# A change to a kernel

A Trainium2 kernel in raw Bass. Each change is traced through the code before it is run; then its result is given, and at the end why.

## The inputs

From the reference program:

~~~python
kernel_name = 'mk_lm_tower_d1_tok_ids512_r4_daef56'
~~~

The reference program's inputs, by name, type and shape:

~~~text
x: int32 [16, 256]
fside_BS_position: float32 [16, 256]
L0_tok_embeddings: float32 [3072, 128]
L0_tok_centers: float32 [3072]
L0_tok_log_variances: float32 [3072]
L0_attn_W_DQ: float32 [128, 64]
L0_attn_W_UQ: float32 [64, 256]
L0_attn_W_QR: float32 [64, 256]
L0_attn_W_DKV: float32 [128, 128]
L0_attn_W_UK: float32 [128, 64]
L0_attn_W_UV: float32 [128, 128]
L0_attn_W_KR: float32 [128, 64]
L0_attn_W_VR: float32 [128, 512]
L0_attn_W_O: float32 [512, 128]
L0_attn_q_ln_w: float32 [64]
L0_attn_kv_ln_w: float32 [128]
L0_attn_q_head_norm_w: float32 [64]
L0_attn_k_head_norm_w: float32 [64]
L0_ffn_w1: float32 [64, 128, 256]
L0_ffn_b1: float32 [64, 256]
L0_ffn_w2: float32 [64, 256, 128]
L0_ffn_b2: float32 [64, 128]
L0_ffn_router_w: float32 [128, 64]
L0_ffn_router_b: float32 [64]
~~~

## The kernel

This version passes the check below. Parts that the changes do not touch are left out, as marked.

~~~python
from contextlib import ExitStack
import numpy as np
import concourse.bass as bass
from concourse import mybir
F32 = mybir.dt.float32
F32R = mybir.dt.float32r
I32 = mybir.dt.int32
ACT = mybir.ActivationFunctionType
ALU = mybir.AluOpType
AX = mybir.AxisListType
P = 128
BATCH, SEQ, DIM = 16, 256, 128
TOKENS = BATCH * SEQ
TILES = TOKENS // P
# ... lines 15 to 18 left out
HEADS, KV, HD, DN, DR = 8, 2, 64, 32, 32
GROUP = HEADS // KV
LQ, LKV = 64, 128
# ... lines 22 to 35 left out
C_Q, C_KV, C_KR, C_COLS = 0, LQ, LQ + LKV, LQ + LKV + KV * DR + DIM
C_RES = C_COLS - DIM
NH = HEADS + KV
def after(eng, sem, value):
    if not isinstance(value, int) or value > 0:
        eng.wait_ge(sem, value)
def hold(eng, sem, value):
    eng.wait_ge(sem, value)
    if not isinstance(value, int):
        eng.nop(nofuse=True)
def chained(eng, sem, done):
    count = [done]
    def link(instruction):
        instruction.then_inc(sem, 1)
        count[0] = count[0] + 1
        hold(eng, sem, count[0])
    return link
def in_pairs(eng, step, n, body=2):
    for t in range(body):
        step(t, t)
    with eng.Fori(1, n // body) as i:
        for b in range(body):
            step(i * body + b, b)
def in_range(t, n):
    return not isinstance(t, int) or 0 <= t < n
# ... lines 61 to 67 left out
        ident = keep("ident", [P, P])
        ones_row = keep("ones_row", [1, P])
        pair_ident = keep("pair_ident", [P, EXPERTS])
        mv = keep("mv", [P, TILES, 2])
# ... lines 72 to 103 left out
                qk = mid.enter_context(nc.sbuf_tensor("qk", [P, TILES, NH, HD], F32))
                v_all = mid.enter_context(nc.sbuf_tensor("v_all", [P, TILES, KV * HD], F32))
                ss = mid.enter_context(nc.sbuf_tensor("ss", [P, TILES, 2], F32))
                hs = mid.enter_context(nc.sbuf_tensor("hs", [P, TILES, NH], F32))
                with ExitStack() as first:
                    c_raw = first.enter_context(nc.sbuf_tensor("c_raw", [P, TILES, C_COLS], F32))
# ... lines 110 to 119 left out
def load_attention(sp, w, loaded, w_dq, w_uq, w_qr, w_dkv, w_uk, w_uv, w_kr, w_vr, w_o, q_ln, kv_ln, q_hn, k_hn,
# ... lines 121 to 125 left out
    half = DR // 2
# ... lines 127 to 144 left out
    for c in range(2):
        at = slice(c * half, (c + 1) * half)
# ... lines 147 to 150 left out
    def sb(name, shape):
        return ctx.enter_context(nc.sbuf_tensor(name, shape, F32))
# ... lines 153 to 161 left out
def setup(nc, tok, pos, centers, logvar, emb, e, ident, pair_ident, ones_row, causal, npos):
    with ExitStack() as ctx:
        def sb(name, shape, dt=F32):
            return ctx.enter_context(nc.sbuf_tensor(name, shape, dt))
        def sem(name):
            return ctx.enter_context(nc.semaphore(name))
# ... lines 168 to 178 left out
        block = ctx.enter_context(nc.Block(name="setup"))
        @block.sync
        def _(sp):
            sp.dma_start(tok_rows[:], tok.rearrange("b (t p) -> (b t) p", p=P)).then_inc(rows_in, 16)
            sp.dma_start(pos_rows[:], pos.rearrange("b (t p) -> (b t) p", p=P)).then_inc(rows_in, 16)
            for to, row in ((e["cent"], centers), (e["neg_prec"], logvar)):
                sp.dma_start(to[:], row.rearrange("(a n) -> a n", a=1).broadcast_to([P, CENTERS])
                             ).then_inc(e["loads"], 16)
            sp.dma_start(e["table"][:], emb.rearrange("(c p) d -> p c d", p=P)).then_inc(e["loads"], 16)
        @block.gpsimd
        def _(pool):
            pool.memset(ident[:], 0.0).then_inc(zeroed, 1)
            pool.memset(causal[:], 0.0).then_inc(zeroed, 1)
            pool.memset(ones_row[:], 1.0).then_inc(zeroed, 1)
            pool.memset(pair_ident[:], 0.0).then_inc(zeroed, 1)
            pool.wait_ge(zeroed, 4)
            pool.affine_select(out=ident[:], in_=ident[:], compare_op=ALU.not_equal, fill=1.0, base=0,
                               pattern=[[-1, P]], channel_multiplier=1).then_inc(masks, 1)
            pool.affine_select(out=pair_ident[:], in_=pair_ident[:], compare_op=ALU.not_equal, fill=1.0, base=0,
                               pattern=[[-1, EXPERTS]], channel_multiplier=1).then_inc(masks, 1)
            pool.wait_ge(masks, 2)
            pool.affine_select(out=pair_ident[:], in_=pair_ident[:], compare_op=ALU.not_equal, fill=1.0,
                               base=-EXPERTS, pattern=[[-1, EXPERTS]], channel_multiplier=1).then_inc(masks, 1)
            pool.affine_select(out=causal[:], in_=causal[:], compare_op=ALU.is_ge, fill=MASKED, base=0,
                               pattern=[[-1, P]], channel_multiplier=1).then_inc(masks, 1)
        @block.vector
        def _(dve):
            dve.wait_ge(rows_in, 32)
            dve.tensor_copy(tok_f[:], tok_rows[:]).then_inc(posf, 1)
            dve.wait_ge(posf, 1)
            dve.scalar_tensor_tensor(out=abs_rows[:], in0=tok_f[:], scalar=CHR_JUMP, in1=pos_rows[:],
                                     op0=ALU.mult, op1=ALU.add).then_inc(abs_ready, 1)
            dve.wait_ge(pos_t, 1)
            dve.tensor_scalar(npos[:], ps_pos[:, 0:TILES], -1.0, None, ALU.mult)
        @block.tensor
        def _(pe):
            pe.wait_ge(masks, 4)
            pe.wait_ge(abs_ready, 1)
            pe.transpose(ps_pos[:, 0:TILES], abs_rows[:], ident[0:TILES, 0:TILES]).then_inc(pos_t, 1)
def embed(nc, e, h, ident, npos, mv, flag, general, load_weights):
# ... lines 219 to 222 left out
    with ExitStack() as ctx:
        def sb(name, shape, dt=F32):
            return ctx.enter_context(nc.sbuf_tensor(kind + name, shape, dt))
        def sem(name):
            return ctx.enter_context(nc.semaphore(kind + name))
# ... lines 228 to 237 left out
        stats = sb("stats", [P, 6])
        mvt = sb("mvt", [P, 2])
# ... lines 240 to 249 left out
        turned = sem("turned")
# ... lines 251 to 255 left out
        block = ctx.enter_context(nc.Block(name=kind + "embed"))
# ... lines 257 to 262 left out
        if load_weights is not None:
            @block.sync
            def _(sp):
                load_weights(sp)
        @block.scalar
        def _(act):
# ... lines 269 to 276 left out
            def copy_out(t):
                if in_range(t, TILES):
                    for k in range(PARTS):
                        act.wait_ge(turned, t * PARTS + (k + 1))
                        after(act, product, t)
                        act.activation(gauss_t[:, k], ps_t[k][:], ACT.Copy).then_inc(copied, 1)
            def step(t, r):
                square(t, r)
                exponential(t - 1, (r - 1) % RING)
                copy_out(t - 3)
            def body(act):
                if not general:
                    act.wait_ge(e["loads"], 48)
                    act.activation(neg_prec[:], neg_prec[:], ACT.Exp, scale=-1.0).then_inc(prec_exp, 1)
# ... lines 291 to 295 left out
        def _(pool):
            def step(t, r):
                pool.wait_ge(squared, t + 1)
                pool.tensor_tensor(z[:, r, :], z[:, r, :], neg_prec[:], ALU.mult).then_inc(z_ready, 1)
            def body(pool):
                if not general:
                    pool.wait_ge(prec, 1)
                in_pairs(pool, step, TILES, RING)
            engine_program(pool, body)
        @block.vector
        def _(dve):
            def quick_select(t, r):
                link = chained(dve, sel_step, t * 6)
# ... lines 309 to 322 left out
                dve.scalar_tensor_tensor(out=gauss[:, r, :], in0=z[:, r, :], scalar=top_b[:, TOPK - 9:TOPK - 8],
                                         in1=gauss[:, r, :], op0=ALU.is_ge, op1=ALU.mult,
                                         accum_out=wsum[:, r:r + 1]).then_inc(chosen, 1)
            def general_select(t, r):
                link = chained(dve, sel_step, t * 5)
# ... lines 328 to 337 left out
            def finish(t, r):
                if not in_range(t, TILES):
                    return
                link = chained(dve, fin_step, t * 4)
# ... lines 342 to 347 left out
                dve.tensor_copy(mv[:, t, :], mvt[:]).then_inc(tile_done, 1)
                hold(dve, tile_done, t + 1)
            def step(t, r):
                (general_select if general else quick_select)(t, r)
                finish(t - 2, (r - 2) % RING)
            def body(dve):
                if not general:
                    dve.memset(ones_col[:], 1.0).then_inc(flag_step, 1)
                    dve.wait_ge(prec_exp, 1)
                    dve.tensor_scalar(neg_prec[:], neg_prec[:], -0.5, None, ALU.mult).then_inc(prec, 1)
# ... lines 358 to 360 left out
                if not general:
                    dve.tensor_reduce(doubts[:], doubt[:], AX.X, ALU.max).then_inc(flag_step, 1)
# ... lines 363 to 366 left out
        def _(pe):
            def step(t, r):
                b = r % 2
                pe.wait_ge(chosen, t + 1)
                for k in range(PARTS):
                    after(pe, copied, (t - 1) * PARTS + (k + 1))
                    for c in range(PC):
                        at = (k * PC + c) * P
                        last = pe.transpose(ps_t[k][:, c, :], gauss[:, r, at:at + P], ident[:])
                    last.then_inc(turned, 1)
                after(pe, tile_done, t - 1)
                for k in range(PARTS):
                    pe.wait_ge(copied, t * PARTS + (k + 1))
                    for c in range(PC):
                        last = pe.matmul(ps_h[:, b, 0:DIM], gauss_t[:, k, c, :], table[:, k * PC + c, :],
                                         start=(k == 0 and c == 0), stop=(k == PARTS - 1 and c == PC - 1))
                last.then_inc(product, 1)
# ... lines 384 to 391 left out
def project(nc, h, ident, w, w_loaded, mv, rstd, c_raw, ss):
    with ExitStack() as ctx:
        def sb(name, shape, dt=F32):
            return ctx.enter_context(nc.sbuf_tensor(name, shape, dt))
        def sem(name):
            return ctx.enter_context(nc.semaphore(name))
        vr_t = sb("vr_t", [P, GROUP, DIM])
        ps_vr = ctx.enter_context(nc.psum_tensor("ps_vr", [P, GROUP, P], F32))
        ps_m = ctx.enter_context(nc.psum_tensor("ps_m", [P, 512], F32))
# ... lines 401 to 410 left out
        ps_c = ctx.enter_context(nc.psum_tensor("ps_c", [P, 2, 512], F32))
# ... lines 412 to 414 left out
        normed = sem("normed")
        turned = sem("p_turned")
# ... lines 417 to 420 left out
        block = ctx.enter_context(nc.Block(name="project"))
        @block.scalar
        def _(act):
            act.wait_ge(var_eps, 1)
            act.activation(root[:], shifted[:], ACT.Sqrt).then_inc(rooted, 1)
            def latents(t, b):
                act.wait_ge(projected, t + 1)
                act.activation(c_raw[:, t, :], ps_c[:, b, 0:C_COLS], ACT.Copy).then_inc(c_copied, 1)
                act.wait_ge(c_copied, t + 1)
                after(act, squared, t)
                act.activation(junk[:, C_Q:C_KV], c_raw[:, t, C_Q:C_KV], ACT.Square, accum_out=ss[:, t, 0:1])
                act.activation(junk[:, C_KV:C_KR], c_raw[:, t, C_KV:C_KR], ACT.Square, accum_out=ss[:, t, 1:2]
                               ).then_inc(squared, 1)
            def step(t, b):
                act.wait_ge(turned, t + 1)
                act.activation(x_t[:, b, :], ps_x[:, b, 0:P], ACT.Copy).then_inc(x_copied, 1)
                if not isinstance(t, int) or t >= 1:
                    latents(t - 1, 1 - b)
            in_pairs(act, step, TILES)
            latents(TILES - 1, 1)
        @block.vector
        def _(dve):
            dve.tensor_scalar(shifted[:], mv[:, :, 1], LN_EPS, None, ALU.add).then_inc(var_eps, 1)
            dve.wait_ge(w_loaded, 16 * LOADS_OF_ATTENTION)
            dve.tensor_scalar(w["q"][:], w["q_in"][:], w["qln"][:, 0:1], None, ALU.mult)
            dve.tensor_scalar(w["kv"][:], w["kv_in"][:], w["kvln"][:, 0:1], None, ALU.mult)
            dve.scalar_tensor_tensor(out=w["k_scale"][:], in0=w["hn"][:, 0:1], scalar=float(HD) ** -0.5,
                                     in1=w["hn"][:, 1:2], op0=ALU.mult, op1=ALU.mult)
# ... lines 449 to 453 left out
            dve.reciprocal(rstd[:], root[:]).then_inc(rstd_ready, 1)
            dve.wait_ge(rstd_ready, 1)
            def add_residual(t):
                dve.wait_ge(c_copied, t + 1)
                dve.tensor_tensor(h[:, t, :], h[:, t, :], c_raw[:, t, C_RES:C_COLS], ALU.add)
            def step(t, b):
                after(dve, turned, t - 1)
                dve.tensor_scalar(xn[:, b, :], h[:, t, :], mv[:, t, 0:1], rstd[:, bass.ds(t, 1)], ALU.subtract,
                                  ALU.mult).then_inc(normed, 1)
                if not isinstance(t, int) or t >= 2:
                    add_residual(t - 2)
            in_pairs(dve, step, TILES)
            add_residual(TILES - 2)
            add_residual(TILES - 1)
        @block.tensor
        def _(pe):
            pe.wait_ge(w_loaded, 16 * LOADS_OF_ATTENTION)
            for j in range(GROUP):
                last = pe.transpose(ps_vr[:, j, :], w["vr_in"][:, j].rearrange("k g d -> k (g d)"), ident[:])
            last.then_inc(vr_turned, 1)
            pe.wait_ge(vr_copied, 1)
            for j in range(GROUP):
                last = pe.matmul(ps_m[:, 0:DIM], vr_t[:, j, :], w["out"][:, j, :], start=(j == 0),
                                 stop=(j == GROUP - 1))
            last.then_inc(m_ready, 1)
            pe.wait_ge(w_ready, 1)
            def product(t, b):
                pe.wait_ge(x_copied, t + 1)
                after(pe, c_copied, t - 1)
                pe.matmul(ps_c[:, b, 0:C_COLS], x_t[:, b, :], w["latent"][:], start=True, stop=True
                          ).then_inc(projected, 1)
            def step(t, b):
                pe.wait_ge(normed, t + 1)
                after(pe, x_copied, t - 1)
                pe.transpose(ps_x[:, b, 0:P], xn[:, b, :], ident[:]).then_inc(turned, 1)
                if not isinstance(t, int) or t >= 1:
                    product(t - 1, 1 - b)
            in_pairs(pe, step, TILES)
            product(TILES - 1, 1)
def heads(nc, ident, w_q, w_kv, cos2, sin2, c_raw, ss, qk, v_all, hs):
    with ExitStack() as ctx:
        def sb(name, shape, dt=F32):
            return ctx.enter_context(nc.sbuf_tensor(name, shape, dt))
        def sem(name):
            return ctx.enter_context(nc.semaphore(name))
        mean_sq = sb("mean_sq", [P, 2, TILES])
        root = sb("h_root", [P, 2, TILES])
        rms = sb("rms", [P, 2, TILES])
        cn = sb("cn", [P, 2, LQ + LKV])
# ... lines 503 to 509 stand in the diff
        mean_ready = sem("mean_ready")
        rooted = sem("h_rooted")
        rms_ready = sem("rms_ready")
        normed = sem("c_normed")
        turned = sem("c_turned")
        c_copied = sem("ct_copied")
# ... lines 516 to 521 stand in the diff
        def _(act):
            act.wait_ge(mean_ready, 2)
            act.activation(root[:], mean_sq[:], ACT.Sqrt).then_inc(rooted, 1)
            def copy_out(t, b):
                act.wait_ge(projected, t + 1)
                act.activation(qk[:, t, 0:HEADS, :], ps_q[:, b, :].rearrange("p (n d) -> p n d", d=HD), ACT.Copy)
                act.activation(qk[:, t, HEADS:NH, 0:DN], ps_kv[:, b, 0:KV * DN].rearrange("p (n d) -> p n d", d=DN),
                               ACT.Copy)
                act.activation(v_all[:, t, :], ps_kv[:, b, KV * DN:KV * (DN + HD)], ACT.Copy)
                act.activation(qk[:, t, HEADS:NH, DN:HD], c_raw[:, t, C_KR:C_RES].rearrange("p (n d) -> p n d", d=DR),
                               ACT.Copy).then_inc(out_copied, 1)
            def step(t, b):
                act.wait_ge(turned, t + 1)
                act.activation(c_t[0:LQ, b, 0:P], ps_ct[0:LQ, b, 0:P], ACT.Copy)
                act.activation(c_t[:, b, P:2 * P], ps_ct[:, b, P:2 * P], ACT.Copy).then_inc(c_copied, 1)
                if not isinstance(t, int) or t >= 1:
                    copy_out(t - 1, 1 - b)
            in_pairs(act, step, TILES)
            copy_out(TILES - 1, 1)
        @block.vector
        def _(dve):
            for k, n in enumerate((LQ, LKV)):
                dve.tensor_scalar(mean_sq[:, k, :], ss[:, :, k], 1.0 / n, RMS_EPS, ALU.mult, ALU.add
                                  ).then_inc(mean_ready, 1)
# ... lines 546 to 574 stand in the diff
                pe.wait_ge(c_copied, t + 1)
                after(pe, out_copied, t - 1)
                pe.matmul(ps_q[:, b, :], c_t[0:LQ, b, 0:P], w_q[:].rearrange("k j g d -> k (j g d)"), start=True,
                          stop=True)
                pe.matmul(ps_kv[:, b, 0:KV * (DN + HD)], c_t[:, b, P:2 * P], w_kv[:], start=True, stop=True
                          ).then_inc(projected, 1)
            def step(t, b):
                pe.wait_ge(normed, t + 1)
                if not isinstance(t, int) or t >= 2:
                    hold(pe, c_copied, t - 1)
                pe.transpose(ps_ct[0:LQ, b, 0:P], cn[:, b, 0:LQ], ident[:])
                pe.transpose(ps_ct[:, b, P:2 * P], cn[:, b, LQ:], ident[:]).then_inc(turned, 1)
                if not isinstance(t, int) or t >= 1:
                    product(t - 1, 1 - b)
            in_pairs(pe, step, TILES)
            product(TILES - 1, 1)
def attend(nc, h, ident, causal, w_out, k_scale, qk, v_all, hs, mv):
    UNITS = 2 * BATCH
    with ExitStack() as ctx:
        def sb(name, shape, dt=F32):
            return ctx.enter_context(nc.sbuf_tensor(name, shape, dt))
        def sem(name):
            return ctx.enter_context(nc.semaphore(name))
        mean_sq = sb("a_mean_sq", [P, TILES, NH])
# ... lines 599 to 611 stand in the diff
        ps_s = ctx.enter_context(nc.psum_tensor("ps_s", [P, HEADS, SEQ], F32))
        ps_p = ctx.enter_context(nc.psum_tensor("ps_p", [P, HEADS, P], F32))
        ps_qy = ctx.enter_context(nc.psum_tensor("ps_qy", [P, GROUP, P], F32))
        ps_ko = ctx.enter_context(nc.psum_tensor("ps_ko", [P, GROUP, P], F32))
        mean_ready = sem("a_mean_ready")
        rooted = sem("a_rooted")
        rms_ready = sem("a_rms_ready")
        qk_normed = sem("qk_normed")
        qk_turned = sem("qk_turned")
        qk_copied = sem("qk_copied")
        scored = sem("scored")
        masked = sem("masked")
# ... lines 624 to 630 stand in the diff
        o_copied = sem("o_copied")
        y_ready = sem("y_ready")
        y_added = sem("y_added")
        mv_step = sem("mv_step")
        block = ctx.enter_context(nc.Block(name="attend"))
# ... lines 636 to 804 stand in the diff
            return ctx.enter_context(nc.sbuf_tensor(name, shape, dt))
        def sem(name):
            return ctx.enter_context(nc.semaphore(name))
        rw = sb("rw", [P, EXPERTS])
        rb = sb("rb", [1, EXPERTS])
        shifted = sb("r_shifted", [P, TILES])
        root = sb("r_root", [P, TILES])
        xn = sb("r_xn", [P, 2, DIM])
        x_s = sb("x_s", [P, 2, P])
        neg_max = sb("r_neg_max", [P, 2, 1])
        e1 = sb("e1", [P, 2, EXPERTS])
        s1 = sb("s1", [P, 2, 1])
        r1 = sb("r1", [P, 2, 1])
        neg_r1 = sb("neg_r1", [P, 2, 1])
        neg_p = sb("neg_p", [P, 2, EXPERTS])
        left = sb("left", [P, EXPERTS])
        low = sb("low", [P, 8])
        e2 = sb("e2", [P, 2, EXPERTS])
        top = sb("top", [P, EXPERTS])
        s2 = sb("s2", [P, 1])
        r2 = sb("r2", [P, 1])
        c_hi = sb("c_hi", [P, EXPERTS], F32R)
        c_pair = sb("c_pair", [P, 2, 2 * EXPERTS])
        ps_x = ctx.enter_context(nc.psum_tensor("r_ps_x", [P, 2, 512], F32))
        ps_l = ctx.enter_context(nc.psum_tensor("ps_l", [P, 2, 512], F32))
        ps_c = ctx.enter_context(nc.psum_tensor("r_ps_c", [P, 2, 512], F32))
# ... lines 831 to 834 left out
        normed = sem("r_normed")
        turned = sem("r_turned")
# ... lines 837 to 840 left out
        max_ready = sem("r_max_ready")
# ... lines 842 to 848 left out
        block = ctx.enter_context(nc.Block(name="route"))
        def cols(t):
            return bass.ds(t * P, P)
        @block.sync
        def _(sp):
            sp.dma_start(rw[:], router_rev).then_inc(loads, 16)
            sp.dma_start(rb[:], router_b_rev.rearrange("(a n) -> a n", a=1)).then_inc(loads, 16)
        @block.scalar
        def _(act):
            act.wait_ge(var_eps, 1)
            act.activation(root[:], shifted[:], ACT.Sqrt).then_inc(rooted, 1)
            def copy_x(t, b):
                act.wait_ge(turned, t + 1)
                after(act, x_used, t - 1)
                act.activation(x_s[:, b, :], ps_x[:, b, 0:P], ACT.Copy).then_inc(x_copied, 1)
                act.activation(x_hi[:, cols(t)], ps_x[:, b, 0:P], ACT.Copy).then_inc(hi_ready, 1)
            def first_exp(t, b):
                act.wait_ge(max_ready, t + 1)
                act.activation(e1[:, b, :], ps_l[:, b, 0:EXPERTS], ACT.Exp, bias=neg_max[:, b, :],
                               accum_out=s1[:, b, :]).then_inc(exp_one, 1)
            def second_exp(t, b):
                act.wait_ge(probs, t + 1)
                act.activation(e2[:, b, :], neg_p[:, b, :], ACT.Exp, bias=neg_r1[:, b, :], scale=-1.0
                               ).then_inc(exp_two, 1)
            def copy_pair(t, b):
                act.wait_ge(pair_turned, t + 1)
                act.activation(comb_t[:, cols(t)], ps_c[:, b, 0:P], ACT.Copy).then_inc(pair_copied, 1)
            def step(t, b):
                copy_x(t, b)
                if not isinstance(t, int) or t >= 2:
                    copy_pair(t - 2, b)
                first_exp(t, b)
                second_exp(t, b)
# ... lines 882 to 885 left out
        def _(pool):
            def step(t, b):
                pool.wait_ge(hi_ready, t + 1)
                pool.tensor_tensor(x_lo[:, cols(t)], x_s[:, b, :], x_hi[:, cols(t)].bitcast(F32), ALU.subtract
                                   ).then_inc(x_used, 1)
            in_pairs(pool, step, TILES)
        @block.vector
        def _(dve):
            dve.tensor_scalar(shifted[:], mv[:, :, 1], LN_EPS, None, ALU.add).then_inc(var_eps, 1)
            dve.wait_ge(rooted, 1)
            dve.reciprocal(rstd[:], root[:]).then_inc(rstd_ready, 1)
            dve.wait_ge(rstd_ready, 1)
            def norm(t, b):
                after(dve, turned, t - 1)
                dve.tensor_scalar(xn[:, b, :], h[:, t, :], mv[:, t, 0:1], rstd[:, bass.ds(t, 1)], ALU.subtract,
                                  ALU.mult).then_inc(normed, 1)
            def probabilities(t, b):
                dve.wait_ge(logits, t + 1)
                dve.tensor_reduce(neg_max[:, b, :], ps_l[:, b, 0:EXPERTS], AX.X, ALU.max, negate=True
                                  ).then_inc(max_ready, 1)
                dve.wait_ge(exp_one, t + 1)
            def choose(t, b):
                link = chained(dve, top_step, t * STEPS)
# ... lines 909 to 930 left out
            STEPS = 1 + 2 * 3 + 1 + 3
            norm(0, 0)
            def step(t, b):
                probabilities(t, b)
                choose(t, b)
# ... lines 936 to 946 left out
        def _(pe):
# ... lines 948 to 953 left out
            def turn_pair(t, b):
                pe.wait_ge(pair_ready, t + 1)
                after(pe, pair_copied, t - 1)
                pe.transpose(ps_c[:, b, 0:P], c_pair[:, b, :], ident[:]).then_inc(pair_turned, 1)
            def step(t, r):
                b = r % 2
                pe.wait_ge(normed, t + 1)
                after(pe, hi_ready, t - 1)
                pe.transpose(ps_x[:, b, 0:P], xn[:, b, :], ident[:]).then_inc(turned, 1)
                logit(t, b)
                if not isinstance(t, int) or t >= 2:
                    turn_pair(t - 2, b)
# ... lines 966 to 968 left out
def experts(nc, h, ident, pair_ident, x_hi, x_lo, comb_t, w1, b1, w2, b2_rev, out):
    LAG = 4
    STEPS = 2 * EXPERTS
    RING = LAG
    BODY = 2 * WRING
    ROUNDS = EXPERTS // WRING
    HC = HIDDEN // P
    with ExitStack() as ctx:
        def sb(name, shape, dt=F32):
            return ctx.enter_context(nc.sbuf_tensor(name, shape, dt))
        def sem(name):
            return ctx.enter_context(nc.semaphore(name))
# ... lines 981 to 995 left out
        ps_h = ctx.enter_context(nc.psum_tensor("f_ps_h", [P, 2, HC, GT], F32))
        ps_c = ctx.enter_context(nc.psum_tensor("f_ps_c", [P, 2, GT], F32))
# ... lines 998 to 1012 left out
        y_added = sem("f_y_added")
        stored = sem("stored")
        block = ctx.enter_context(nc.Block(name="experts"))
        y_tokens = out.rearrange("b s d -> (b s) d").rearrange("(w t p) d -> w p t d", w=SWEEPS, p=P)
        @block.sync
        def _(sp):
# ... lines 1019 to 1025 left out
            def store(w):
                sp.wait_ge(y_added, w + 2)
# ... lines 1028 to 1043 left out
        def _(pool):
# ... lines 1045 to 1063 left out
        def _(act):
            def gelu(S, e, r):
                hold(act, hidden, S + 1)
                for c in range(HC):
                    last = act.activation(act_out[:, r % 2, c, :], ps_h[:, r % 2, c, :], ACT.Gelu,
                                          bias=b1_t[:, c, bass.ds(e, 1)])
# ... lines 1070 to 1091 left out
        def _(dve):
# ... lines 1093 to 1099 left out
            def scale(S, r, reuse):
# ... lines 1101 to 1111 left out
            with dve.Fori(0, SWEEPS) as w:
# ... lines 1113 to 1123 left out
                for g in range(2):
                    dve.wait_ge(y_turned, w * 2 + (g + 1))
                    last = dve.tensor_tensor(y[:, g * GT // P:(g + 1) * GT // P, :],
# ... lines 1127 to 1130 left out
        def _(pe):
            pe.wait_ge(stored, 16)
            for c in range(HC):
                last = pe.transpose(ps_h[:, 0, 0, c * EXPERTS:(c + 1) * EXPERTS], b1_rows[:, c * P:(c + 1) * P],
# ... lines 1135 to 1139 left out
            def first(S, e, w, r, reuse):
# ... lines 1141 to 1146 left out
                for c in range(HC):
                    at = slice(c * P, (c + 1) * P)
                    pe.matmul(ps_h[:, g, c, :], w_hi[:, k, 0, at], x_hi[:, tokens(w, g)], start=True, stop=False)
                    pe.matmul(ps_h[:, g, c, :], w_hi[:, k, 0, at], x_lo[:, tokens(w, g)], start=False, stop=False)
                    last = pe.matmul(ps_h[:, g, c, :], w_lo[:, k, 0, at], x_hi[:, tokens(w, g)], start=False,
                                     stop=True)
                last.then_inc(hidden, 1)
            def second(S, r, last_step):
                g, k, slot = r % 2, r // 2, r % RING
                pe.wait_ge(lo_ready, S + 1)
                for c in range(HC):
                    at = slice(c * P, (c + 1) * P)
                    pe.matmul(ps_y[:, g, :], w_hi[:, k, 1, at], s_hi[:, slot, c, :], start=False, stop=False)
                    pe.matmul(ps_y[:, g, :], w_hi[:, k, 1, at], s_lo[:, slot, c, :], start=False, stop=False)
                    last = pe.matmul(ps_y[:, g, :], w_lo[:, k, 1, at], s_hi[:, slot, c, :], start=False,
                                     stop=last_step and c == HC - 1)
                last.then_inc(summed, 1)
            with pe.Fori(0, SWEEPS) as w:
# ... lines 1165 to 1173 left out
                with pe.Fori(1, STEPS // BODY) as i:
                    for r in range(BODY):
                        at = start + i * BODY
# ... lines 1177 to 1189 left out
    half = DR // 2
    inv_freq = 1.0 / 500000.0 ** (np.arange(0, DR, 2, dtype=np.float32) / DR)
    freqs = np.outer(np.arange(SEQ, dtype=np.float32), inv_freq)
    cos, sin = np.cos(freqs).astype(np.float32), np.sin(freqs).astype(np.float32)
# ... lines 1194 to 1221 left out
~~~

## The check

Each version is built for the chip and then run in the instruction-level simulator with its race detector on. The run must end, and the outputs must be finite and agree with the reference within bounds. A version can fail by a data race, a semaphore race, a deadlock, NaN or inf, wrong values, a read of memory that it has not written, or a refusal by the build. The simulator fills memory that was never written with NaN and refuses most reads of bytes that still belong to an earlier tile.

## Change 1, to the kernel above

~~~diff
--- before.py
+++ after.py
@@ -503,7 +503,7 @@
         c_t = sb("c_t", [P, 2, 2 * P])
         turned_cos = sb("turned_cos", [P, NH, DR])
         turned_sin = sb("turned_sin", [P, NH, DR])
-        sq = sb("sq", [P, NH, HD])
+        sq = sb("sq", [P, 2, NH, HD])
         ps_ct = ctx.enter_context(nc.psum_tensor("ps_ct", [P, 2, 512], F32))
         ps_q = ctx.enter_context(nc.psum_tensor("ps_q", [P, 2, 512], F32))
         ps_kv = ctx.enter_context(nc.psum_tensor("ps_kv", [P, 2, 512], F32))
@@ -516,6 +516,9 @@
         projected = sem("qkv_projected")
         out_copied = sem("qkv_copied")
         rope_step = sem("rope_step")
+        roped = sem("roped")
+        squares = sem("squares")
+        head_sums = sem("head_sums")
         block = ctx.enter_context(nc.Block(name="heads"))
         half = DR // 2
         @block.scalar
@@ -546,29 +549,45 @@
             dve.wait_ge(rooted, 1)
             dve.reciprocal(rms[:], root[:]).then_inc(rms_ready, 1)
             dve.wait_ge(rms_ready, 1)
+            def cn_of(t, b):
+                if in_range(t, TILES):
+                    after(dve, turned, t - 1)
+                    dve.tensor_scalar(cn[:, b, 0:LQ], c_raw[:, t, C_Q:C_KV], rms[:, 0, bass.ds(t, 1)], None, ALU.mult)
+                    dve.tensor_scalar(cn[:, b, LQ:], c_raw[:, t, C_KV:C_KR], rms[:, 1, bass.ds(t, 1)], None, ALU.mult
+                                      ).then_inc(normed, 1)
             def rope(t, b):
-                dve.wait_ge(out_copied, t + 1)
-                link = chained(dve, rope_step, t * 3)
-                x = qk[:, t, :, DN:HD]
-                cos = cos2[:, b:b + 1, :].broadcast_to([P, NH, DR])
-                sin = sin2[:, b:b + 1, :].broadcast_to([P, NH, DR])
-                dve.tensor_tensor(turned_cos[:], x, cos, ALU.mult)
-                dve.tensor_tensor(turned_sin[:, :, 0:half], qk[:, t, :, DN + half:HD], sin[:, :, 0:half], ALU.mult)
-                link(dve.tensor_tensor(turned_sin[:, :, half:DR], qk[:, t, :, DN:DN + half], sin[:, :, half:DR],
-                                       ALU.mult))
-                link(dve.tensor_tensor(x, turned_cos[:], turned_sin[:], ALU.add))
-                link(dve.tensor_tensor(sq[:], qk[:, t], qk[:, t], ALU.mult))
-                dve.tensor_reduce(hs[:, t, :], sq[:], AX.X, ALU.add)
+                if in_range(t, TILES):
+                    dve.wait_ge(out_copied, t + 1)
+                    link = chained(dve, rope_step, t)
+                    x = qk[:, t, :, DN:HD]
+                    cos = cos2[:, b:b + 1, :].broadcast_to([P, NH, DR])
+                    sin = sin2[:, b:b + 1, :].broadcast_to([P, NH, DR])
+                    if not isinstance(t, int) or t >= 1:
+                        hold(dve, roped, t)
+                    dve.tensor_tensor(turned_sin[:, :, 0:half], qk[:, t, :, DN + half:HD], sin[:, :, 0:half],
+                                      ALU.mult)
+                    dve.tensor_tensor(turned_sin[:, :, half:DR], qk[:, t, :, DN:DN + half], sin[:, :, half:DR],
+                                      ALU.mult)
+                    link(dve.tensor_tensor(turned_cos[:], x, cos, ALU.mult))
+                    dve.tensor_tensor(x, turned_cos[:], turned_sin[:], ALU.add).then_inc(roped, 1)
+            def sum_up(t, b):
+                if in_range(t, TILES):
+                    dve.wait_ge(squares, t + 1)
+                    dve.tensor_reduce(hs[:, t, :], sq[:, b], AX.X, ALU.add).then_inc(head_sums, 1)
+            def step(t, r):
+                cn_of(t, r % 2)
+                rope(t - 2, r % 2)
+                sum_up(t - 3, (r - 3) % 2)
+            in_pairs(dve, step, TILES, 4)
+            for t in range(TILES, TILES + 3):
+                step(t, t)
+        @block.gpsimd
+        def _(pool):
             def step(t, b):
-                after(dve, turned, t - 1)
-                dve.tensor_scalar(cn[:, b, 0:LQ], c_raw[:, t, C_Q:C_KV], rms[:, 0, bass.ds(t, 1)], None, ALU.mult)
-                dve.tensor_scalar(cn[:, b, LQ:], c_raw[:, t, C_KV:C_KR], rms[:, 1, bass.ds(t, 1)], None, ALU.mult
-                                  ).then_inc(normed, 1)
-                if not isinstance(t, int) or t >= 2:
-                    rope(t - 2, b)
-            in_pairs(dve, step, TILES)
-            rope(TILES - 2, 0)
-            rope(TILES - 1, 1)
+                pool.wait_ge(roped, t + 1)
+                after(pool, head_sums, t - 1)
+                pool.tensor_tensor(sq[:, b], qk[:, t], qk[:, t], ALU.mult).then_inc(squares, 1)
+            in_pairs(pool, step, TILES)
         @block.tensor
         def _(pe):
             def product(t, b):
@@ -599,13 +618,14 @@
         rms = sb("a_rms", [P, TILES, NH])
         qkn = sb("qkn", [P, 2, NH, HD])
         v_s = sb("v_s", [P, 2, 2, KV * HD])
-        q_t = sb("q_t", [P, GROUP, P])
+        q_t = sb("q_t", [P, 2, GROUP, P])
         k_t = sb("k_t", [P, 2, SEQ])
         sm = sb("sm", [P, 4, HEADS, SEQ])
         neg_max = sb("neg_max", [P, 4, HEADS])
         rowsum = sb("rowsum", [P, 4, HEADS])
         rinv = sb("rinv", [P, 4, HEADS])
         p_t = sb("p_t", [P, 2, HEADS, P])
+        o_n = sb("o_n", [P, GROUP, KV, HD])
         o_t = sb("o_t", [P, GROUP, P])
         stats = sb("a_stats", [P, 6])
         mvt = sb("a_mvt", [P, 2])
@@ -624,7 +644,9 @@
         max_ready = sem("max_ready")
         exp_done = sem("exp_done")
         rinv_ready = sem("rinv_ready")
-        weights_ready = sem("weights_ready")
+        v_ready = sem("v_ready")
+        o_normed = sem("o_normed")
+        o_turned = sem("o_turned")
         p_turned = sem("p_turned")
         p_copied = sem("p_copied")
         mixed = sem("mixed")
@@ -636,169 +658,173 @@
         def blocks_before(u, r):
             whole = u // 2 if isinstance(u, int) else (u - r % 2) // 2
             return whole * 3 + r % 2
+        def all_steps(eng, step):
+            in_pairs(eng, step, UNITS - 4, 4)
+            for u in range(UNITS - 4, UNITS + 3):
+                step(u, u % 4)
         @block.scalar
         def _(act):
             act.wait_ge(mean_ready, 1)
             act.activation(mean_sq[:], mean_sq[:], ACT.Sqrt).then_inc(rooted, 1)
             def copy_qk(u, r):
-                q, s = r % 2, r // 2 % 2
-                act.wait_ge(qk_turned, u + 1)
-                act.activation(q_t[:], ps_qy[:], ACT.Copy)
-                act.activation(k_t[:, s, q * P:(q + 1) * P], ps_ko[:, 0, :], ACT.Copy, scale=k_scale[:, 0:1]
-                               ).then_inc(qk_copied, 1)
+                if in_range(u, UNITS):
+                    q, s = r % 2, r // 2 % 2
+                    act.wait_ge(qk_turned, u + 1)
+                    act.activation(q_t[:, q], ps_qy[:], ACT.Copy)
+                    act.activation(k_t[:, s, q * P:(q + 1) * P], ps_ko[:, 0, :], ACT.Copy, scale=k_scale[:, 0:1]
+                                   ).then_inc(qk_copied, 1)
+            def copy_p(u, r, k):
+                if in_range(u, UNITS):
+                    act.wait_ge(p_turned, blocks_before(u, r) + k + 1)
+                    act.activation(p_t[:, k], ps_p[:], ACT.Copy).then_inc(p_copied, 1)
             def copy_o(u):
-                act.wait_ge(mixed, u + 1)
-                act.activation(o_t[:], ps_ko[:], ACT.Copy).then_inc(o_copied, 1)
+                if in_range(u, UNITS):
+                    act.wait_ge(o_turned, u + 1)
+                    act.activation(o_t[:], ps_qy[:], ACT.Copy).then_inc(o_copied, 1)
             def exps(u, r):
-                keys = (r % 2 + 1) * P
-                act.wait_ge(max_ready, u + 1)
-                for n in range(HEADS):
-                    last = act.activation(sm[:, r, n, 0:keys], sm[:, r, n, 0:keys], ACT.Exp,
-                                          bias=neg_max[:, r, n:n + 1], accum_out=rowsum[:, r, n:n + 1])
-                last.then_inc(exp_done, 1)
+                if in_range(u, UNITS):
+                    keys = (r % 2 + 1) * P
+                    act.wait_ge(max_ready, u + 1)
+                    for n in range(HEADS):
+                        last = act.activation(sm[:, r, n, 0:keys], sm[:, r, n, 0:keys], ACT.Exp,
+                                              bias=neg_max[:, r, n:n + 1], accum_out=rowsum[:, r, n:n + 1])
+                    last.then_inc(exp_done, 1)
             def step(u, r):
-                copy_qk(u, r)
-                if not isinstance(u, int) or u >= 2:
-                    copy_o(u - 2)
-                exps(u, r)
-            in_pairs(act, step, UNITS, 4)
-            copy_o(UNITS - 2)
-            copy_o(UNITS - 1)
+                copy_o(u - 3)
+                copy_p(u - 2, (r - 2) % 4, 0)
+                copy_qk(u + 1, (r + 1) % 4)
+                if r % 2:
+                    copy_p(u - 2, (r - 2) % 4, 1)
+                exps(u - 1, (r - 1) % 4)
+            copy_qk(0, 0)
+            all_steps(act, step)
         @block.gpsimd
         def _(pool):
             pool.wait_ge(rms_ready, 1)
-            def norm_qk(u, r):
+            def step(u, r):
                 q, s = r % 2, r // 2 % 2
                 after(pool, qk_turned, u - 1)
                 pool.tensor_tensor(qkn[:, q], qk[:, u], rms[:, bass.ds(u, 1), :].rearrange("p a n -> p (a n)")
-                                   .unsqueeze(2).broadcast_to([P, NH, HD]), ALU.mult)
+                                   .unsqueeze(2).broadcast_to([P, NH, HD]), ALU.mult).then_inc(qk_normed, 1)
                 after(pool, mixed, u - 2 - q)
-                pool.tensor_copy(v_s[:, s, q, :], v_all[:, u, :]).then_inc(qk_normed, 1)
-            def norm_weights(u, r):
-                keys = (r % 2 + 1) * P
-                pool.wait_ge(rinv_ready, u + 1)
-                pool.tensor_tensor(sm[:, r, :, 0:keys], sm[:, r, :, 0:keys],
-                                   rinv[:, r, :].unsqueeze(2).broadcast_to([P, HEADS, keys]), ALU.mult
-                                   ).then_inc(weights_ready, 1)
-            def step(u, r):
-                norm_qk(u, r)
-                if not isinstance(u, int) or u >= 1:
-                    norm_weights(u - 1, (r - 1) % 4)
+                pool.tensor_copy(v_s[:, s, q, :], v_all[:, u, :]).then_inc(v_ready, 1)
             in_pairs(pool, step, UNITS, 4)
-            norm_weights(UNITS - 1, 3)
         @block.vector
         def _(dve):
             dve.tensor_scalar(mean_sq[:], hs[:], 1.0 / HD, RMS_EPS, ALU.mult, ALU.add).then_inc(mean_ready, 1)
             dve.wait_ge(rooted, 1)
             dve.reciprocal(rms[:], mean_sq[:]).then_inc(rms_ready, 1)
-            def copy_p(u, r, block_count, k):
-                dve.wait_ge(p_turned, block_count + 1)
-                dve.tensor_copy(p_t[:, k], ps_p[:]).then_inc(p_copied, 1)
-            def invert(u, r):
-                dve.wait_ge(exp_done, u + 1)
-                dve.reciprocal(rinv[:, r, :], rowsum[:, r, :]).then_inc(rinv_ready, 1)
+            def add_y(u):
+                if in_range(u, UNITS):
+                    dve.wait_ge(y_ready, u + 1)
+                    dve.tensor_tensor(h[:, u, :], h[:, u, :], ps_ko[:, 0, :], ALU.add).then_inc(y_added, 1)
             def mask(u, r):
-                q = r % 2
-                dve.wait_ge(scored, u + 1)
-                if q:
-                    dve.tensor_copy(sm[:, r, :, 0:P], ps_s[:, :, 0:P])
-                dve.tensor_tensor(sm[:, r, :, q * P:(q + 1) * P], ps_s[:, :, q * P:(q + 1) * P],
-                                  causal[:].unsqueeze(1).broadcast_to([P, HEADS, P]), ALU.add).then_inc(masked, 1)
-                dve.wait_ge(masked, u + 1)
-                dve.tensor_reduce(neg_max[:, r, :], sm[:, r, :, 0:(q + 1) * P], AX.X, ALU.max, negate=True
-                                  ).then_inc(max_ready, 1)
-            def add_y(u):
-                link = chained(dve, mv_step, u * 2)
-                dve.wait_ge(y_ready, u + 1)
-                dve.tensor_tensor(h[:, u, :], h[:, u, :], ps_qy[:, 0, :], ALU.add).then_inc(y_added, 1)
-                hold(dve, y_added, u + 1)
-                link(dve.bn_stats(stats[:], h[:, u, :]))
-                link(dve.bn_aggr(mvt[:], stats[:]))
-                dve.tensor_copy(mv[:, u, :], mvt[:])
+                if in_range(u, UNITS):
+                    q = r % 2
+                    dve.wait_ge(scored, u + 1)
+                    if q:
+                        dve.tensor_copy(sm[:, r, :, 0:P], ps_s[:, :, 0:P])
+                    dve.tensor_tensor(sm[:, r, :, q * P:(q + 1) * P], ps_s[:, :, q * P:(q + 1) * P],
+                                      causal[:].unsqueeze(1).broadcast_to([P, HEADS, P]), ALU.add
+                                      ).then_inc(masked, 1)
+                    dve.wait_ge(masked, u + 1)
+                    dve.tensor_reduce(neg_max[:, r, :], sm[:, r, :, 0:(q + 1) * P], AX.X, ALU.max, negate=True
+                                      ).then_inc(max_ready, 1)
+            def norm_o(u, r):
+                if in_range(u, UNITS):
+                    dve.wait_ge(exp_done, u + 1)
+                    dve.reciprocal(rinv[:, r, :], rowsum[:, r, :]).then_inc(rinv_ready, 1)
+                    hold(dve, rinv_ready, u + 1)
+                    dve.wait_ge(mixed, u + 1)
+                    dve.tensor_tensor(o_n[:].rearrange("p j g d -> p g j d"),
+                                      ps_ko[:].rearrange("p a b -> p (a b)").rearrange("p (g j d) -> p g j d", g=KV,
+                                                                                       j=GROUP),
+                                      rinv[:, r, :].rearrange("p (g j) -> p g j", g=KV).unsqueeze(3)
+                                      .broadcast_to([P, KV, GROUP, HD]), ALU.mult).then_inc(o_normed, 1)
+            def statistics(u):
+                if in_range(u, UNITS):
+                    link = chained(dve, mv_step, u * 3)
+                    hold(dve, y_added, u + 1)
+                    link(dve.bn_stats(stats[:], h[:, u, :]))
+                    link(dve.bn_aggr(mvt[:], stats[:]))
+                    link(dve.tensor_copy(mv[:, u, :], mvt[:]))
             def step(u, r):
-                old = not isinstance(u, int) or u >= 2
-                if old:
-                    first = blocks_before(u - 2, r)
-                    copy_p(u - 2, r, first, 0)
-                if not isinstance(u, int) or u >= 1:
-                    invert(u - 1, (r - 1) % 4)
-                if old and r % 2:
-                    copy_p(u - 2, r, first + 1, 1)
-                mask(u, r)
-                if old:
-                    add_y(u - 2)
-            in_pairs(dve, step, UNITS, 4)
-            copy_p(UNITS - 2, 2, blocks_before(UNITS - 2, 0), 0)
-            invert(UNITS - 1, 3)
-            add_y(UNITS - 2)
-            for k in range(2):
-                copy_p(UNITS - 1, 3, blocks_before(UNITS - 1, 1) + k, k)
-            add_y(UNITS - 1)
+                add_y(u - 3)
+                mask(u - 1, (r - 1) % 4)
+                statistics(u - 3)
+                norm_o(u - 2, (r - 2) % 4)
+            all_steps(dve, step)
         @block.tensor
         def _(pe):
-            def turn_p(u, r, count, k):
-                if k == 0:
-                    pe.wait_ge(weights_ready, u + 1)
-                after(pe, p_copied, count)
-                for n in range(HEADS):
-                    last = pe.transpose(ps_p[:, n, :], sm[:, r, n, k * P:(k + 1) * P], ident[:])
-                last.then_inc(p_turned, 1)
+            def project_out(u):
+                if in_range(u, UNITS):
+                    pe.wait_ge(o_copied, u + 1)
+                    for j in range(GROUP):
+                        last = pe.matmul(ps_ko[:, 0, :], o_t[:, j, :], w_out[:, j, :], start=(j == 0),
+                                         stop=(j == GROUP - 1))
+                    last.then_inc(y_ready, 1)
+            def turn_p(u, r, k):
+                if in_range(u, UNITS):
+                    if k == 0:
+                        pe.wait_ge(exp_done, u + 1)
+                    after(pe, p_copied, blocks_before(u, r) + k)
+                    for n in range(HEADS):
+                        last = pe.transpose(ps_p[:, n, :], sm[:, r, n, k * P:(k + 1) * P], ident[:])
+                    last.then_inc(p_turned, 1)
             def turn_qk(u, r):
-                q = r % 2
-                pe.wait_ge(qk_normed, u + 1)
-                after(pe, y_added, u - 2)
-                after(pe, o_copied, u - 2)
-                for j in range(GROUP):
-                    pe.transpose(ps_qy[:, j, :], qkn[:, q, KV * j:KV * (j + 1), :].rearrange("p n d -> p (n d)"),
-                                 ident[:])
-                pe.transpose(ps_ko[:, 0, :], qkn[:, q, HEADS:NH, :].rearrange("p n d -> p (n d)"), ident[:]
-                             ).then_inc(qk_turned, 1)
-            def mix(u, r, count):
-                q, s = r % 2, r // 2 % 2
-                pe.wait_ge(p_copied, count + q + 1)
-                for g in range(KV):
-                    for k in range(q + 1):
-                        last = pe.matmul(ps_ko[g * HD:(g + 1) * HD, :, :], v_s[:, s, k, g * HD:(g + 1) * HD],
-                                         p_t[:, k, g * GROUP:(g + 1) * GROUP, :], start=(k == 0), stop=(k == q))
-                last.then_inc(mixed, 1)
+                if in_range(u, UNITS):
+                    q = r % 2
+                    pe.wait_ge(qk_normed, u + 1)
+                    after(pe, y_added, u - 3)
+                    for j in range(GROUP):
+                        pe.transpose(ps_qy[:, j, :], qkn[:, q, KV * j:KV * (j + 1), :].rearrange("p n d -> p (n d)"),
+                                     ident[:])
+                    pe.transpose(ps_ko[:, 0, :], qkn[:, q, HEADS:NH, :].rearrange("p n d -> p (n d)"), ident[:]
+                                 ).then_inc(qk_turned, 1)
+            def mix(u, r, turning):
+                if in_range(u, UNITS):
+                    q, s = r % 2, r // 2 % 2
+                    if turning:
+                        pe.wait_ge(qk_copied, u + 4)
+                    else:
+                        pe.wait_ge(y_added, u)
+                    pe.wait_ge(v_ready, u + 1)
+                    pe.wait_ge(p_copied, blocks_before(u, r) + q + 1)
+                    for n in range(HEADS):
+                        at = slice(n // GROUP * HD, (n // GROUP + 1) * HD)
+                        for k in range(q + 1):
+                            last = pe.matmul(ps_o[:, n, :], p_t[:, k, n, :], v_s[:, s, k, at], start=(k == 0),
+                                             stop=(k == q))
+                    last.then_inc(mixed, 1)
             def score(u, r):
-                q, s = r % 2, r // 2 % 2
-                pe.wait_ge(qk_copied, u + 1)
-                after(pe, masked, u)
-                for j in range(GROUP):
-                    for g in range(KV):
-                        at = slice(g * HD, (g + 1) * HD)
-                        last = pe.matmul(ps_s[:, g * GROUP + j, 0:(q + 1) * P], q_t[at, j, :],
-                                         k_t[at, s, 0:(q + 1) * P], start=True, stop=True)
-                last.then_inc(scored, 1)
-            def project_out(u):
-                pe.wait_ge(o_copied, u + 1)
-                for j in range(GROUP):
-                    last = pe.matmul(ps_qy[:, 0, :], o_t[:, j, :], w_out[:, j, :], start=(j == 0),
-                                     stop=(j == GROUP - 1))
-                last.then_inc(y_ready, 1)
+                if in_range(u, UNITS):
+                    q, s = r % 2, r // 2 % 2
+                    pe.wait_ge(qk_copied, u + 1)
+                    after(pe, masked, u)
+                    for j in range(GROUP):
+                        for g in range(KV):
+                            at = slice(g * HD, (g + 1) * HD)
+                            last = pe.matmul(ps_s[:, g * GROUP + j, 0:(q + 1) * P], q_t[at, q, j, :],
+                                             k_t[at, s, 0:(q + 1) * P], start=True, stop=True)
+                    last.then_inc(scored, 1)
+            def turn_o(u):
+                if in_range(u, UNITS):
+                    pe.wait_ge(o_normed, u + 1)
+                    for j in range(GROUP):
+                        last = pe.transpose(ps_qy[:, j, :], o_n[:, j].rearrange("p g d -> p (g d)"), ident[:])
+                    last.then_inc(o_turned, 1)
             def step(u, r):
-                old = not isinstance(u, int) or u >= 2
-                if old:
-                    first = blocks_before(u - 2, r)
-                    turn_p(u - 2, (r - 2) % 4, first, 0)
-                turn_qk(u, r)
-                if old and r % 2:
-                    turn_p(u - 2, (r - 2) % 4, first + 1, 1)
-                if old:
-                    pe.wait_ge(qk_copied, u + 1)
-                    mix(u - 2, (r - 2) % 4, first)
+                project_out(u - 3)
+                turn_p(u - 2, (r - 2) % 4, 0)
+                turn_qk(u + 1, (r + 1) % 4)
+                if r % 2:
+                    turn_p(u - 2, (r - 2) % 4, 1)
+                mix(u - 2, (r - 2) % 4, in_range(u + 1, UNITS))
                 score(u, r)
-                if old:
-                    project_out(u - 2)
-            in_pairs(pe, step, UNITS, 4)
-            for u in (UNITS - 2, UNITS - 1):
-                for k in range(u % 2 + 1):
-                    turn_p(u, u % 4, blocks_before(u, u) + k, k)
-                after(pe, o_copied, u)
-                mix(u, u % 4, blocks_before(u, u))
-                after(pe, y_added, u)
-                project_out(u)
+                turn_o(u - 2)
+            ps_o = ps_ko[:].rearrange("p a b -> p (a b)").rearrange("p (n d) -> p n d", d=HD)
+            turn_qk(0, 0)
+            all_steps(pe, step)
 def route(nc, h, ident, ones_row, router_rev, router_b_rev, mv, rstd, x_hi, x_lo, comb_t):
     with ExitStack() as ctx:
         def sb(name, shape, dt=F32):
~~~

### Trace

1. Hunks in order.
   - heads: `sq` becomes [P, 2, NH, HD]. New semaphores `roped`, `squares`, `head_sums`. DVE is split into `cn_of`, `rope`, `sum_up`; the squaring moves to gpsimd.
   - attend buffers: `q_t` doubles, `o_n` is new, `weights_ready` goes, and `v_ready`, `o_normed`, `o_turned` come.
   - attend schedule: `all_steps`, with `copy_qk(0, 0)` and `turn_qk(0, 0)` before the loop and unit u+1 turned in step u.
   - attend ACT takes over `copy_p`. Pool loses `norm_weights`. DVE gains `norm_o` and `statistics`.
   - attend PE: `mix` writes `ps_o`, a view of `ps_ko`. `turn_o` uses `ps_qy`. `project_out` moves to `ps_ko[:, 0, :]`.

2. heads, DVE. Is `turned_sin` overwritten while the add of tile t-1 still reads it? `hold(dve, roped, t)` needs t increments, and the add of t-1 gives the t-th. Then `link` with base t waits `rope_step` t+1 before the add. At t=0 there is no hold and no earlier reader. This closes.

3. heads, Pool. `pool.wait_ge(roped, t + 1)` follows the add into `qk`, and the DVE had already waited `out_copied`. Slot b of `sq` was last read by `sum_up(t-2)`, which makes `head_sums` t-1, the value waited for. `sum_up(t)` waits `squares` t+1. In the tail, step 34 runs `sum_up(31, 1)`, and slot 31 % 2 = 1 matches. Step 33 runs `rope(31)` with b=1. All 32 tiles are covered.

4. attend loop range. `in_pairs(eng, step, 28, 4)` gives u=0..3, then i=1..6 for u=4..27, and the tail is 28..34. `turn_qk` covers 0 in the prologue and 1..31 in steps 0..30. `project_out` covers 0..31 in steps 3..34. Counts match on every engine; Pool runs 0..31.

5. PSUM space. `ps_s` is 8 KiB, `ps_p` 4 KiB, `ps_qy` and `ps_ko` 2 KiB each: 16 KiB, all eight banks. Hence `ps_qy` and `ps_ko` have one copy, though `q_t` now has two. In SBUF `q_t` and `o_n` add 2 KiB each; the total cannot be formed from the printed lines.

6. Steady state of `ps_qy` and `ps_ko` at u=10.
   - `project_out(7)` waits `o_copied` 8, so `copy_o(7)`, and through `o_turned` and `o_normed` also `norm_o(7)`, are done.
   - `turn_qk(11)` waits `y_added` 8, so `add_y(7)` has read `ps_ko`.
   - `mix(8)` waits `qk_copied` 12, so `copy_qk(11)` has read both banks before `ps_ko` is overwritten.
   - `turn_o(8)` follows on PE. The wait of `mix(8)` also protects `turn_qk(12)` in the next step.
   The steady state holds, and what orders one `turn_qk` against the preceding `copy_qk` there is the wait inside `mix`.

7. First trips: does that wait exist there? `mix` is wrapped in `if in_range(u, UNITS)`, so `mix(-2)` in step 0 and `mix(-1)` in step 1 emit nothing, including no `qk_copied` wait.
   - Prologue: `turn_qk(0)` writes all of `ps_qy` and `ps_ko[:, 0, :]`, then increments `qk_turned` to 1.
   - Step 0: `project_out(-3)` and `turn_p(-2)` are empty. `turn_qk(1)` has `pe.wait_ge(qk_normed, 2)` and `after(pe, y_added, -2)`, which emits nothing. It then transposes into the same `ps_qy` and `ps_ko`.
   - ACT's `copy_qk(0)` starts at `qk_turned` 1 and reads `ps_qy` and `ps_ko`.

8. Could `qk_normed` 2 imply that `copy_qk(0)` finished? Pool step 1 has `after(pool, qk_turned, 0)` and `after(pool, mixed, 1 - 2 - 1)`, both without a wait. Pool waits on nothing from ACT past `rms_ready`, so `qk_normed` can be 2 before the copy even starts. The first wait on `qk_copied` in PE's stream is in `score(0)`, after `turn_qk(1)`. Nothing orders the write with the read.

9. Step 1 repeats it. `score(0)` waited `qk_copied` 1 only. `turn_qk(2)` waits `qk_normed` 3, whose Pool step waits `qk_turned` 1, and `after(pe, y_added, -1)` is empty. `copy_qk(1)`, which would make `qk_copied` 2, may still be reading. In step 2 `turn_p(0, ., 0)` waits `exp_done` 1; ACT issues `exps(0)` after `copy_qk(2)`, and the Trainium skill calls the ScalarE queue strict FIFO, so `turn_qk(3)` is covered there. The hole is thus the first two steps.

10. What the overlap means. The Trainium skill's PSUM page says a TensorE write and a ScalarE read on one bank and quadrant are a collision that the hardware does not arbitrate. Here they even touch the same bytes. The old `score(u)` stood between `turn_qk(u)` and `turn_qk(u+1)` with `qk_copied` u+1; moving `turn_qk` a unit ahead removed that guard.

11. Remaining places.
    - `p_t`: `turn_p(u)` comes after `mix(u-1)` on PE, and matmuls complete in program order, so `p_turned` shields the slot.
    - `v_s`: at u=4, `mixed` ≥ 2 covers both readers of row 0; at u=5, `mixed` ≥ 2 covers `mix(1)`.
    - `k_t` and `q_t`: `copy_qk(4)` needs `qk_turned` 5, issued after `score(2)`.
    - `sm` ring: `mask(u)` follows `scored` u+1, after PE's `turn_p(u-2)`, so slot u-4 is free.
    - `norm_o` operands have three free dimensions and one PSUM input; Pool touches no PSUM.

12. Deadlock check at step u: `project_out(u-3)` needs `copy_o(u-3)`, then `turn_o(u-3)` in step u-1, then `norm_o(u-3)`, whose DVE step first needs `scored` u-1 from PE step u-2. Every edge goes back, so there is no cycle.

13. Ranking. One fault stands: in steps 0 and 1 PE overwrites `ps_qy` and `ps_ko` with no order against ACT's `copy_qk`. The ordering is missing on every schedule, at the start of attend, before any wrong value could reach an output. The forecast is a reported data race; the remaining doubt is whether the pair would be reported.

Verdict before the run: it fails with a data race (chance of passing: 7 in 100).

### Result

The version failed with a data race.

~~~text
PsumBankConflict: PSUM bank conflict (core 0): PE WRITE(ps_qy) and the earlier Activation READ(ps_qy) both use PSUM bank 6, partitions 0-31, and nothing orders them: the earlier instruction is Activation instruction #453 and engine PE is only synchronized with Activation instructions through #452.
Prior Instruction I-3198 : ACT Activation wait:S[qk_turned]>=1 out=[dt.float32@q_t_set:[[1024, 128], [1, 512]]] in=[dt.float32@ps_qy_set:[[512, 128], [1, 512]], 0, 1, 0] func=ActivationFunctionType.Copy 
Current Instruction I-3921 :  PE Matmult wait:S[qk_normed]>=2 out=[dt.float32@ps_qy_set:[[512, 128], [1, 128]]] in=[dt.float32@ident_set:[[128, 128], [1, 128]], dt.float32@qkn_set+640:[[1280, 128], [1, 128]]] start_tensor_calc=True stop_tensor_calc=True is_transpose=True tile_size=(128, 128) tile_position=(0, 0) 
~~~

## Trying a fix

Steps 7 to 9 found it. I-3921 is the first transpose of `turn_qk(1)`: `qk_normed` 2 and the second slot of `qkn`. I-3198, waiting for `qk_turned` 1, is the `q_t` copy of `copy_qk(0)`. `turn_qk(u)` needs `qk_copied` u, which also covers `turn_qk(2)`.

~~~diff
--- before.py
+++ after.py
@@ -775,4 +775,5 @@
                 if in_range(u, UNITS):
                     q = r % 2
+                    after(pe, qk_copied, u)
                     pe.wait_ge(qk_normed, u + 1)
                     after(pe, y_added, u - 3)
~~~

The added wait lets `turn_qk(u)` write `ps_qy` and `ps_ko` only after `copy_qk(u - 1)` has read both. Unit 0 emits none, and later units already meet it through `mix`. ACT issues that copy one step earlier, and its inputs come from earlier PE steps, so no cycle appears. The next increment of `qk_copied` follows this unit's transposes. No buffer is added. What remains is a later fault that the early stop hid, such as in the tail. Chance of passing: 88 in 100.

The patched version passed the check.

The run confirms that the patched version passes; it was not run on a chip. The patch cures the fault by a real order and keeps the whole change. "later units already meet it through `mix`" is false for unit 3: `turn_qk(3)` comes before `mix(0)` in step 2 and is covered by the `exp_done` 1 of `turn_p(0)`. In the loop the wait adds no order. The run did not test the two openings separately.

## Why change 1 failed

The rule comes from the message: accesses of two engines to one PSUM bank and the same partitions must be ordered. Before the change, the `qk_copied` wait in `score(u)` gave that order from unit 0 on.

A chip would be exposed too (not run): the Trainium skill's PSUM page says the hardware does not arbitrate such a pair. Even without a collision in time, the transpose could replace data not yet copied.

The trace in hindsight. The forecast before the change was run was right. Steps 7 and 8 decided it. The place in the message, bank 6, agrees with step 5's sum of 8, 4, 2 and 2 KiB. Two steps are loose. Step 7 offers the empty `mix(-2)` as the missing guard, though its wait would come after `turn_qk(1)`; the empty `mix` stages bear on step 9's hole alone. Step 6 names the wait inside `mix` as what orders `turn_qk(12)` after `copy_qk(11)`, though the `o_copied` wait of `project_out(8)` also does, because ACT issues `copy_o(8)` after `copy_qk(11)`. Step 9's second hole, `turn_qk(2)` against `copy_qk(1)`, is not named by the message; the patched version closes it as well, with a wait for `qk_copied` 2. The result settles step 13's doubt whether the pair would be reported. The passing run also shows that the added waits do not deadlock in the simulator.

To carry over. When a pipelined producer is moved one unit ahead into a single buffer, list its waits for the first trips: a consumer-done wait that lives inside a range-guarded stage is not emitted while that stage is still out of range, and one that stands after the producer in its step cannot guard the first trip against the prologue.
